# A change to a kernel

A Trainium2 kernel in raw Bass. Each change is traced through the code before it is run; then its result is given, and at the end why.

## The inputs

From the reference program:

~~~python
kernel_name = 'mk_flamingo_gated_d1_seqx_r2_4d47ee'
~~~

The reference program's inputs, by name, type and shape:

~~~text
x: float32 [32, 224, 512]
ctx_1024: float32 [32, 750, 512]
g_xattn: float32 [1]
g_ffn: float32 [1]
L0_xattn_Wq: float32 [512, 512]
L0_xattn_bq: float32 [512]
L0_xattn_Wk: float32 [512, 512]
L0_xattn_bk: float32 [512]
L0_xattn_Wv: float32 [512, 512]
L0_xattn_bv: float32 [512]
L0_xattn_Wo: float32 [512, 512]
L0_xattn_bo: float32 [512]
L0_ffn_Wc: float32 [512, 32, 4]
L0_ffn_bc: float32 [32, 4]
L0_ffn_W1: float32 [32, 4, 512, 32]
L0_ffn_b1: float32 [32, 4, 32]
L0_ffn_W2: float32 [32, 4, 512, 32]
L0_ffn_b2: float32 [32, 4, 512]
~~~

## The kernel

This version passes the check below. Parts that the changes do not touch are left out, as marked.

~~~python
import concourse.bass as bass
from concourse import mybir
from contextlib import ExitStack
import numpy as np
F32 = mybir.dt.float32
F32R = mybir.dt.float32r
F16 = mybir.dt.float16
ALU = mybir.AluOpType
ACT = mybir.ActivationFunctionType
AX = mybir.AxisListType
P = 128
BANK = 512
EPS = 1e-5
UP = 256.0
TIE = 1e-6
def ev(index, per, k=0):
    return per * index + k + 1
class Shapes:
    def __init__(self, x, ctx, wc, w1):
        self.B, self.Q, self.C = x.shape
        self.K = ctx.shape[1]
        self.G, self.S = wc.shape[1:]
        self.ES = self.G * self.S
        self.F = w1.shape[3]
        self.DT = self.C // P
        self.QT = [(0, P), (P, self.Q - P)]
# ... lines 27 to 31 left out
def wait_apart(eng, sem, value, passed):
    eng.wait_ge(sem, value)
    eng.sem_inc(passed, 1)
def attention_and_routing(nc, sh, a, scratch, permT_all):
    B, Q, C, K, DT, KP, KC, QT = sh.B, sh.Q, sh.C, sh.K, sh.DT, sh.KP, sh.KC, sh.QT
    G, NB, ES = sh.G, sh.NB, sh.ES
    SCALE = float(C) ** -0.5
# ... lines 39 to 42 left out
    with ExitStack() as es:
        def sb(name, shape, dt=F32):
            return es.enter_context(nc.sbuf_tensor(name, shape, dt))
        def sem(name):
            return es.enter_context(nc.semaphore(name))
        qkH, qkL = (sb(f"w_qk{h}", [P, DT, C], F32R) for h in "HL")
        woH, woL = (sb(f"w_o{h}", [P, DT, C], F32R) for h in "HL")
        wvoH, wvoL = (sb(f"w_vo{h}", [P, DT, C], F32R) for h in "HL")
        qk_bias = sb("qk_bias", [P, DT])
        key_bias_row = sb("key_bias_row", [P, C])
        key_bias_const = sb("key_bias_const", [P, 1])
        out_bias_row = sb("out_bias_row", [P, C])
        gate = sb("gate", [P, 1])
        wc = sb("wc", [P, DT, ES])
        bc = sb("bc", [P, 1])
        tie = sb("tie", [P, NB, G])
        ident = sb("ident", [P, P])
        minus_half = sb("minus_half", [P, 2])
        mv1, mv2 = (sb(f"mean_var{n}", [P, 2, 2]) for n in (1, 2))
        ctx_raw = [sb(f"ctx_raw{p}", [KP, KC, C]) for p in range(2)]
        x = [sb(f"x{p}", [P, 2, C]) for p in range(2)]
        xn = sb("xn", [P, 2, C])
# ... lines 65 to 70 stand in the diff
        def load_xn(sp, b):
            for q, (q0, n) in enumerate(QT):
# ... lines 73 to 78 stand in the diff
                    return ws.enter_context(nc.sbuf_tensor(name, shape, dt))
# ... lines 80 to 94 stand in the diff
                turned = wsem("wo_turned")
                turned_copied = wsem("wo_turned_copied")
                product = wsem("product_ready")
                split_high, split_low = wsem("weight_high_made"), wsem("weight_low_made")
                high = wsem("high_half_made")
                low = wsem("low_half_made")
                rows = wsem("row_ready")
                rows_out = wsem("row_copied")
                gate_done = wsem("gate_done")
                summed = wsem("bias_summed")
# ... lines 105 to 111 stand in the diff
                                sp.dma_start(cols[:, n, :], a[f"L0_xattn_{name}"].rearrange("(t p) -> p t", p=P)).then_inc(small, 16)
                        sp.dma_start(bo_row[:, :], a["L0_xattn_bo"].rearrange("(o c) -> o c", o=1).broadcast_to([P, C])).then_inc(small, 16)
                        sp.dma_start(g_raw[:, :], a["g_xattn"].rearrange("(o c) -> o c", o=1).broadcast_to([P, 1])).then_inc(small, 16)
                        sp.dma_start(wc[:, :, :], a["L0_ffn_Wc"].rearrange("(t p) e s -> p t (e s)", p=P)).then_inc(small, 16)
                        with nc.allow_non_contiguous_dma(reason="a bias as a column"):
                            sp.dma_start(bc[:, :], a["L0_ffn_bc"].rearrange("e (s o) -> (e s) o", o=1)).then_inc(small, 16)
                        load_xn(sp, 0)
                        load_ctx(sp, 0, 0)
                        load_x(sp, 0, 0)
                        load_ctx(sp, 1, 1)
                        load_x(sp, 1, 1)
                    @block.gpsimd
                    def _(pool):
                        pool.memset(ident[:, :], 0.0).then_inc(iota, 1)
                        pool.memset(minus_half[:, :], -0.5).then_inc(iota, 1)
                        pool.wait_ge(iota, 2)
                        pool.affine_select(out=ident[:, :], in_=ident[:, :], compare_op=ALU.not_equal, fill=1.0,
                                           base=0, pattern=[[-1, P]], channel_multiplier=1).then_inc(iota, 1)
                        for mv in (mv1, mv2):
                            pool.memset(mv[:, :, :], 0.0).then_inc(iota, 1)
# ... lines 132 to 137 stand in the diff
                            (lh, ll), (rh, rl) = lhs, rhs
# ... lines 139 to 145 stand in the diff
                            mm.then_inc(product, 1)
                        for t in range(DT):
                            product_of(4 + t, split["Wq"], split["Wk"], t)
                        pe.wait_ge(iota, 3)
                        pe.wait_ge(loaded["Wo"], 16)
                        for t in range(DT):
                            for o in range(DT):
                                mm = pe.transpose(ps[:, t, o * P:(o + 1) * P], raw["Wo"][:, o, t * P:(t + 1) * P], ident[:, :])
                            mm.then_inc(turned, 1)
                        pe.wait_ge(wide_made, 2)
                        pe.wait_ge(low, DT)
                        for h in range(DT):
                            mm = pe.matmul(ps[:, 5, :], wide[:, 1, h, :], raw["Wq"][:, h, :], start=(h == 0), stop=(h == DT - 1))
                        mm.then_inc(rows, 1)
                        for t in range(DT):
                            for h in range(DT):
                                mm = pe.matmul(ps[:, 6, t:t + 1], raw["Wk"][:, h, t * P:(t + 1) * P], cols[:, 0, h:h + 1],
                                               start=(h == 0), stop=(h == DT - 1))
                        mm.then_inc(rows, 1)
                        for h in range(DT):
                            mm = pe.matmul(ps[:, 7, 0:1], wide[:, 1, h, :], cols[:, 0, h:h + 1], start=(h == 0), stop=(h == DT - 1))
                        mm.then_inc(rows, 1)
                        pe.wait_ge(turned_copied, DT)
                        for h in range(DT):
                            mm = pe.matmul(ps[:, 4, :], wide[:, 0, h, :], woT[:, h, :], start=(h == 0), stop=(h == DT - 1))
                        mm.then_inc(rows, 1)
                        pe.wait_ge(split_low, 3 * DT)
                        pe.wait_ge(low, 2 * DT)
                        for t in range(DT):
# ... lines 175 to 191 stand in the diff
                        for t in range(DT):
                            act.wait_ge(turned, t + 1)
                            act.activation(woH[:, t, :], ps[:, t, :], ACT.Copy).then_inc(high, 1)
# ... lines 195 to 211 stand in the diff
                        product_lows(qkH, qkL, 0, 4)
                        for t in range(DT):
                            dve.wait_ge(high, DT + t + 1)
                            dve.tensor_copy(woT[:, t, :], ps[:, t, :]).then_inc(turned_copied, 1)
                            dve.wait_ge(turned_copied, t + 1)
                            dve.tensor_tensor(woL[:, t, :], woT[:, t, :], woH[:, t, :].bitcast(F32), ALU.subtract).then_inc(low, 1)
                        dve.wait_ge(rows, 4)
                        dve.tensor_tensor(out_bias_row[:, :], ps[:, 4, :], bo_row[:, :], ALU.add).then_inc(summed, 1)
                        dve.wait_ge(summed, 1)
                        dve.wait_ge(gate_done, 1)
                        dve.tensor_scalar(out_bias_row[:, :], out_bias_row[:, :], gate[:, :], None, ALU.mult).then_inc(rows_out, 1)
# ... lines 223 to 228 stand in the diff
        ctxTH, ctxTL = (sb(f"ctxT{h}", [P, DT, K], F32R) for h in "HL")
        xnTH, xnTL = (sb(f"xnT{h}", [P, DT, Q], F32R) for h in "HL")
        atH, atL = (sb(f"at{h}", [P, DT, Q], F32R) for h in "HL")
        probs = sb("probs", [P, 2, K])
        pTH, pTL = (sb(f"probsT{h}", [KP, KC, Q], F32R) for h in "HL")
        oTH, oTL = (sb(f"oT{h}", [P, DT, Q], F32R) for h in "HL")
        xn2 = sb("xn2", [P, 2, C])
        dot_junk = sb("dot_junk", [P, C], F16)
# ... lines 237 to 245 stand in the diff
        total = sb("prob_sum", [P, 2])
        share = sb("gate_over_sum", [P, 2, 2])
        best = sb("best_logit", [P, NB])
        ps = es.enter_context(nc.psum_tensor("ps", [P, 8 * BANK], F32))
        x_out = [sem(f"x_out{p}") for p in range(2)]
        halves_out = sem("halves_out")
        ctxT_ready, ctxT_high, ctxT_low = sem("ctxT_ready"), sem("ctxT_high"), sem("ctxT_low")
        xnT_ready, xnT_high, xnT_low = sem("xnT_ready"), sem("xnT_high"), sem("xnT_low")
        at_ready, at_high, at_low = sem("at_ready"), sem("at_high"), sem("at_low")
        scores_ready, probs_ready = sem("scores_ready"), sem("probs_ready")
        pT_ready, pT_high, pT_low = sem("pT_ready"), sem("pT_high"), sem("pT_low")
        oT_ready, oT_high, oT_low = sem("oT_ready"), sem("oT_high"), sem("oT_low")
        direct_ready, direct_added = sem("direct_ready"), sem("direct_added")
        attended_ready, attended_added = sem("attended_ready"), sem("attended_added")
# ... lines 260 to 270 stand in the diff
        best_found, perm_ready = sem("best_found"), sem("perm_ready")
        def by_part(v):
            return v.rearrange("n (p t) -> n t p", t=DT)
        def bank(n, rows=P, cols=BANK):
            return ps[0:rows, n * BANK:n * BANK + cols]
        FILLS = ([("xnT", n, 1) for n in range(2)] + [("xn2T", n, -1) for n in range(2)] + [("pT", n, 0) for n in range(3)]
                 + [("ctxT", 0, 1), ("logits", 0, -1)] + [("ctxT", n, 1) for n in range(1, 8)])
        FREED = {"xn2T": (xn2T_copied, 2), "ctxT": (ctxT_low, 8), "logits": (logits_read, 1), "pT": (pT_low, 3), "xnT": (xnT_low, 2)}
        def ring(kind, n):
            at = next(f for f, (k, m, _) in enumerate(FILLS) if (k, m) == (kind, n))
            return at, 4 + at % 4
        def exists(step, batch_off):
            if not isinstance(step, int):
                return True
            return 0 <= step + batch_off < B
        def wait_ring(pe, step, kind, n):
            at, _ = ring(kind, n)
            back = 0
            while True:
                at -= 4
                if at < 0:
                    at, back = at + len(FILLS), back + 1
                k, m, off = FILLS[at]
                if isinstance(step, int) and step - back < -1:
                    return
                if not isinstance(step, int) or exists(step - back, off):
                    freed, per = FREED[k]
# ... lines 298 to 304 stand in the diff
                one(1, 1)
            pairs = max((B - 4) // 2, 0)
            if pairs:
                with eng.Fori(1, 1 + pairs) as m:
                    one(2 * m, 0)
                    one(2 * m + 1, 1)
            for s in range(2 + 2 * pairs, B - 1):
                one(s, s % 2)
            one(B - 1, (B - 1) % 2)
            one(B, B % 2)
        def flags(s):
            if not isinstance(s, int):
                return True, True, True, True
            return s >= 1, 0 <= s < B, 0 <= s + 1 < B, s + 2 < B
        def ctx_arrived(b, par):
            return 8 * (b - par) + 16
        def x_arrived(b, par):
            return 16 * (b - par) + 32
        def score_view(q):
            n = QT[q][1]
# ... lines 325 to 327 left out
        with nc.Block() as block:
            @block.sync
            def _(sp):
                def one(s, par):
                    tail, now, nxt, after = flags(s)
                    if tail:
                        t = s - 1
                        o = 1 - par
                        for q, (q0, n) in enumerate(QT):
                            sp.wait_ge(attended_added, ev(t, 2, q))
                            sp.dma_start(scratch["x2"][t, q0:q0 + n, :], x[o][0:n, q, :]).then_inc(x_out[o], 16)
                    if now and after:
                        sp.wait_ge(ctxT_ready, ev(s, 8, 7))
                        sp.wait_ge(ctx_low, ev(s, KC, KC - 1))
                        load_ctx(sp, s + 2, par)
                    if tail and nxt:
                        sp.wait_ge(x_out[o], 16 * (t - o) + 32)
                        sp.wait_ge(xn2_ready, ev(t, 2, 1))
                        load_x(sp, s + 1, o)
                    if tail:
                        for q, (q0, n) in enumerate(QT):
                            sp.wait_ge(half_low, ev(t, 2, q))
                            sp.dma_start(scratch["halves"][t, q0:q0 + n], halves[0:n, q, :, :, :]).then_inc(halves_out, 16)
                    if nxt and after:
                        sp.wait_ge(xnT_ready, ev(s + 1, 2, 1))
                        sp.wait_ge(keydot, ev(s + 1, 2, 1))
                        load_xn(sp, s + 2)
                    if isinstance(s, int) and s == B:
                        for o in range(2):
                            sp.wait_ge(x_out[o], 32 * (B // 2 if B % 2 == 0 else (B + 1 - o) // 2))
                        sp.wait_ge(halves_out, 32 * B)
                steps(sp, one)
            @block.gpsimd
# ... lines 361 to 380 stand in the diff
                            pool.tensor_tensor(ctxL[:, c, :], ctx_raw[1 - par][:, c, :], ctxH[:, c, :].bitcast(F32),
                                               ALU.subtract).then_inc(ctx_low, 1)
                steps(pool, one)
            @block.scalar
            def _(act):
                def one(s, par):
                    tail, now, nxt, _ = flags(s)
                    t, f = s - 1, s + 1
                    def exps(q):
                        n = QT[q][1]
                        act.wait_ge(shift_ready, ev(s, 2, q))
                        if not isinstance(s, int) or s >= 1:
                            act.wait_ge(pT_ready, ev(s - 1, 3, 2))
                        act.activation(probs[0:n, q, :].rearrange("p (a b) -> p a b", b=KH), score_view(q),
                                       ACT.Exp, bias=shift[0:n, q, 1:2], scale=SCALE,
                                       accum_out=total[0:n, q:q + 1]).then_inc(probs_ready, 1)
                    def high_pair(dst, kind, b, per, n, ready, done, rows=P):
                        act.wait_ge(ready, ev(b, per, n))
                        _, bk = ring(kind, n)
                        act.activation(dst[:, 2 * n:2 * n + 2, :], bank(bk, rows, 2 * Q).rearrange("p (a q) -> p a q", a=2),
                                       ACT.Copy).then_inc(done, 1)
# ... lines 402 to 406 left out
                    def ctxT_highs(ns):
                        for n in ns:
                            act.wait_ge(ctxT_ready, ev(f, 8, n))
                            _, bk = ring("ctxT", n)
                            act.activation(ctxTH[:, n // 2, n % 2 * KH:n % 2 * KH + KH], bank(bk, P, KH), ACT.Copy).then_inc(ctxT_high, 1)
                    def oT_highs(h):
                        act.wait_ge(oT_ready, ev(s, 2, h))
                        act.activation(oTH[:, 2 * h:2 * h + 2, :], bank(2 + h, P, 2 * Q).rearrange("p (a q) -> p a q", a=2),
                                       ACT.Copy).then_inc(oT_high, 1)
# ... lines 416 to 422 left out
                    if tail:
                        if not isinstance(s, int) or t >= 1:
                            act.wait_ge(halves_out, 32 * t)
                        for q, (_, n) in enumerate(QT):
                            act.wait_ge(xn2_ready, ev(t, 2, q))
                            act.activation(halves[0:n, q, :, 0, :], by_part(xn2[0:n, q, :]), ACT.Copy, scale=UP).then_inc(half_high, 1)
# ... lines 429 to 454 left out
                    if nxt:
                        act.wait_ge(ctx_in[1 - par], ctx_arrived(f, 1 - par))
                        for c in range(KC):
                            act.activation(ctxH[:, c, :], ctx_raw[1 - par][:, c, :], ACT.Copy).then_inc(ctx_high, 1)
                steps(act, one)
            @block.vector
            def _(dve):
                def one(s, par):
# ... lines 463 to 465 left out
                    if tail:
                        for q, (_, n) in enumerate(QT):
# ... lines 468 to 470 left out
                            dve.scalar_tensor_tensor(xt[0:n, q, :], bank(2 + q, n), share[0:n, q, 1:2], xt[0:n, q, :],
                                                     ALU.mult, ALU.add).then_inc(attended_added, 1)
                            dve.wait_ge(attended_added, ev(t, 2, q))
                            dve.bn_stats(st2[0:n, q, :], xt[0:n, q, :]).then_inc(stats2, 1)
                        for q, (_, n) in enumerate(QT):
                            wait_apart(dve, stats2, ev(t, 2, q), passed_dve)
                            dve.bn_aggr(mv2[0:n, q, :], st2[0:n, q, :]).then_inc(meanvar2, 1)
                    def maxes(q):
                        n = QT[q][1]
# ... lines 480 to 483 left out
                        dve.tensor_scalar(shift[0:n, q, 0:1], top[0:n, q:q + 1], kb[0:n, q, 1:2], -SCALE, ALU.add, ALU.mult).then_inc(shift_part, 1)
                        dve.wait_ge(shift_part, ev(s, 2, q))
                        dve.scalar_tensor_tensor(shift[0:n, q, 1:2], kb[0:n, q, 1:2], SCALE, shift[0:n, q, 0:1],
                                                 ALU.mult, ALU.add).then_inc(shift_ready, 1)
                    def low_pair(lo, hi, kind, b, per, n, high, done, rows=P):
# ... lines 489 to 491 left out
                        dve.tensor_tensor(lo[:, at, :], bank(bk, rows, 2 * Q).rearrange("p (a q) -> p a q", a=2),
                                          hi[:, at, :].bitcast(F32), ALU.subtract).then_inc(done, 1)
                    def at_lows(h):
                        dve.wait_ge(at_high, ev(f, 4, 2 * h + 1))
                        for m in (2 * h, 2 * h + 1):
                            ins = dve.scalar_tensor_tensor(atL[:, m, :], bank(h)[:, m % 2 * Q:m % 2 * Q + Q], qk_bias[:, m:m + 1],
                                                           atH[:, m, :].bitcast(F32), ALU.add, ALU.subtract)
                        ins.then_inc(at_low, 1)
                    def ctxT_lows(ns):
                        for n in ns:
# ... lines 502 to 504 left out
                            dve.tensor_tensor(ctxTL[:, n // 2, at], bank(bk, P, KH), ctxTH[:, n // 2, at].bitcast(F32),
                                              ALU.subtract).then_inc(ctxT_low, 1)
                    def oT_lows(h):
                        dve.wait_ge(oT_high, ev(s, 2, h))
                        at = slice(2 * h, 2 * h + 2)
                        dve.tensor_tensor(oTL[:, at, :], bank(2 + h, P, 2 * Q).rearrange("p (a q) -> p a q", a=2),
                                          oTH[:, at, :].bitcast(F32), ALU.subtract).then_inc(oT_low, 1)
                    def add_direct(q):
                        n = QT[q][1]
                        dve.wait_ge(direct_ready, ev(f, 2, q))
                        dve.wait_ge(bias_added, ev(f, 2, q))
                        dve.scalar_tensor_tensor(xf[0:n, q, :], bank(q, n), gate[0:n, :], xf[0:n, q, :],
                                                 ALU.mult, ALU.add).then_inc(direct_added, 1)
                    if now:
                        maxes(0)
                    if tail:
                        dve.wait_ge(rstd2, ev(t, 1))
# ... lines 522 to 524 left out
                        for q, (_, n) in enumerate(QT):
                            dve.tensor_scalar(xn2[0:n, q, :], xt[0:n, q, :], mv2[0:n, q, 0:1], rs2[0:n, q:q + 1],
                                              ALU.subtract, ALU.mult).then_inc(xn2_ready, 1)
# ... lines 528 to 530 left out
                    if tail:
                        for q, (_, n) in enumerate(QT):
                            dve.wait_ge(half_high, ev(t, 2, q))
                            dve.wait_ge(xn2_ready, ev(t, 2, q))
                            dve.scalar_tensor_tensor(halves[0:n, q, :, 1, :], by_part(xn2[0:n, q, :]), UP, halves[0:n, q, :, 0, :],
                                                     ALU.mult, ALU.subtract).then_inc(half_low, 1)
                    if now:
                        maxes(1)
                    if nxt:
                        at_lows(0)
                        for q, (_, n) in enumerate(QT):
                            dve.wait_ge(xn_ready, ev(f, 2, q))
                            if q:
                                dve.wait_ge(keydot, ev(f, 2, q - 1))
                            dve.tensor_tensor_reduce(out=dot_junk[0:n, :], in0=xn[0:n, q, :], in1=key_bias_row[0:n, :],
                                                     scale=1.0, scalar=0.0, op0=ALU.mult, op1=ALU.add,
                                                     accum_out=kb[0:n, q, 0:1]).then_inc(keydot, 1)
                        at_lows(1)
                        for q, (_, n) in enumerate(QT):
                            dve.wait_ge(keydot, ev(f, 2, q))
                            dve.tensor_scalar(kb[0:n, q, 1:2], kb[0:n, q, 0:1], key_bias_const[0:n, :], None, ALU.add).then_inc(keybias, 1)
# ... lines 552 to 557 left out
                    if tail:
                        dve.wait_ge(logits_ready, ev(t, 1))
                        _, bk = ring("logits", 0)
                        dve.scalar_tensor_tensor(logits[:, 0, :, :], bank(bk, P, Q).rearrange("p (n t) -> p n t", t=G), bc[:, 0:1],
                                                 tie[:, :, :], ALU.add, ALU.add).then_inc(logits_read, 1)
                        dve.wait_ge(logits_read, ev(t, 1))
                        dve.tensor_reduce(best[:, :], logits[:, 0, :, :], AX.X, ALU.max).then_inc(best_found, 1)
                        dve.wait_ge(best_found, ev(t, 1))
                        dve.tensor_tensor(permT_all[:, bass.ds(t * Q, Q)].rearrange("p (n t) -> p n t", t=G), logits[:, 0, :, :],
                                          best[:, :].unsqueeze(2).broadcast_to([P, NB, G]), ALU.is_equal).then_inc(perm_ready, 1)
                    if nxt:
                        ctxT_lows(range(1, 4))
                    if now:
                        for q, (_, n) in enumerate(QT):
                            dve.wait_ge(probs_ready, ev(s, 2, q))
                            dve.reciprocal(share[0:n, q, 0:1], total[0:n, q:q + 1]).then_inc(recip, 1)
                        for q, (_, n) in enumerate(QT):
                            dve.wait_ge(recip, ev(s, 2, q))
                            dve.tensor_scalar(share[0:n, q, 1:2], share[0:n, q, 0:1], gate[0:n, :], None, ALU.mult).then_inc(share_ready, 1)
                        oT_lows(0)
# ... lines 578 to 596 stand in the diff
            @block.tensor
            def _(pe):
                def three(out, lhs, rhs, first, last):
                    (lh, ll), (rh, rl) = lhs, rhs
                    pe.matmul(out, lh, rl, start=first, stop=False)
                    pe.matmul(out, ll, rh, start=False, stop=False)
                    return pe.matmul(out, lh, rh, start=False, stop=last)
                def ctx_turn(f, s, par, ns):
                    for n in ns:
                        wait_ring(pe, s, "ctxT", n)
                        _, bk = ring("ctxT", n)
                        for j in range(3):
                            c = n % 2 * 3 + j
                            mm = pe.transpose(bank(bk)[:, j * KP:(j + 1) * KP], ctx_raw[1 - par][:, c, n // 2 * P:(n // 2 + 1) * P],
                                              ident[0:KP, 0:KP])
                        mm.then_inc(ctxT_ready, 1)
                def turn_tokens(src, kind, s, done):
                    for h in range(2):
                        wait_ring(pe, s, kind, h)
                        _, bk = ring(kind, h)
                        for d in (2 * h, 2 * h + 1):
                            for q, (q0, n) in enumerate(QT):
# ... lines 619 to 621 left out
                def one(s, par):
                    tail, now, nxt, _ = flags(s)
                    t, f = s - 1, s + 1
                    def scores(q):
                        q0, n = QT[q]
# ... lines 627 to 644 left out
                    def out_tile(bk, q, lhs, rhs, done):
                        q0, n = QT[q]
# ... lines 647 to 654 left out
                    if nxt:
                        pe.wait_ge(xn_ready, ev(f, 2, 1))
                        turn_tokens(xn, "xnT", s, xnT_ready)
# ... lines 658 to 671 left out
                    if now:
                        pe.wait_ge(probs_ready, ev(s, 2, 1))
                        for n in range(3):
                            wait_ring(pe, s, "pT", n)
                            _, bk = ring("pT", n)
                            for j, c in enumerate((2 * n, 2 * n + 1)):
                                for q, (q0, rows) in enumerate(QT):
# ... lines 679 to 719 left out
def experts_up(nc, sh, a, scratch, permT_all):
    ES, F, N, DT, C = sh.ES, sh.F, sh.N, sh.DT, sh.C
# ... lines 722 to 732 left out
    with ExitStack() as es:
        def sb(name, shape, dt=F32):
            return es.enter_context(nc.sbuf_tensor(name, shape, dt))
        def sem(name):
            return es.enter_context(nc.semaphore(name))
# ... lines 738 to 769 left out
        with nc.Block() as block:
# ... lines 771 to 788 left out
                def one(k, par):
                    if not first(k, 1):
                        sp.wait_ge(up_done, ev(k - 2, DT, DT - 1))
                    if not first(k):
                        load_w1(k, par)
                        store(k - 1, 1 - par)
# ... lines 795 to 803 left out
            def _(pool):
# ... lines 805 to 810 left out
                def one(k, par):
                    for f in range(FILLS):
                        if first(k):
                            pool.wait_ge(perm_copied, min((f + 1) * FT, TT))
                        if not first(k, 1):
                            pool.wait_ge(gathered, ev(k - 2, PER, (DT - 1) * FILLS + f))
                        ts = slice(f * FT, (f + 1) * FT)
                        pool.tensor_tensor(pick[par][:, ts, :, :], perm[:, ts, bass.ds(k * EB, EB)].unsqueeze(3).broadcast_to([P, FT, EB, GP]),
                                           pieces[:, :].unsqueeze(1).unsqueeze(1).broadcast_to([P, FT, EB, GP]), ALU.mult).then_inc(pick_made, 1)
                blocks(pool, one)
            def evacuate(eng, which, k, parts):
                for t in parts:
                    for f in range(FILLS):
# ... lines 824 to 831 left out
                        if which == 0:
                            eng.activation(dst, src, ACT.Copy, scale=1.0 / UP).then_inc(moved[0], 1)
                        else:
                            eng.tensor_scalar(dst, src, 1.0 / UP, None, ALU.mult).then_inc(moved[1], 1)
            @block.scalar
            def _(act):
                def one(k, par):
                    evacuate(act, 0, k, range(1))
                    if not first(k):
                        relu(k - 1, 1 - par)
                    evacuate(act, 0, k, range(1, DT))
# ... lines 843 to 860 left out
                def one(k, par):
                    evacuate(dve, 1, k, range(DT))
# ... lines 863 to 907 left out
                def one(k, par):
                    for t in range(DT):
                        gather(k, par, t)
                        if t > 0:
                            up(k, par, t - 1)
                        elif not first(k):
                            up(k - 1, 1 - par, DT - 1)
                blocks(pe, one)
                up(BLKS - 1, 1, DT - 1)
def experts_down(nc, sh, a, scratch, out):
    ES, F, N, DT, C, G = sh.ES, sh.F, sh.N, sh.DT, sh.C, sh.G
# ... lines 919 to 923 left out
    QW = C // 4
    HW = C // 2
# ... lines 926 to 934 left out
    with ExitStack() as es:
        def sb(name, shape, dt=F32):
            return es.enter_context(nc.sbuf_tensor(name, shape, dt))
        def sem(name):
            return es.enter_context(nc.semaphore(name))
        w2T = sb("w2T", [P, NJ, C])
# ... lines 941 to 947 left out
        b2H, b2L = (sb(f"b2{h}", [P, C], F32R) for h in "HL")
# ... lines 949 to 979 left out
        with nc.Block() as block:
# ... lines 981 to 1018 left out
                def one(k):
                    here, before = parts(k)
                    if before:
                        pairs(k - 1, 1)
                    if here and not (known(k) and k + 1 >= NBLK):
                        sp.wait_ge(wide_made, ev(k, FQ, FQ - 1))
                        load_hidden(k + 1)
                        sp.wait_ge(perm_cast, ev(k, 1))
                        load_choices(k + 1)
                    if here:
                        pairs(k, 0)
# ... lines 1030 to 1033 left out
            def _(pool):
                make_masks(nc, pool, pieces, masks)
                pool.wait_ge(masks, 3)
                def one(k):
                    if not parts(k)[0]:
                        return
                    pool.wait_ge(hid_in, 16 * ev(k, 1))
                    for g in range(FQ):
                        if not (known(k) and k == 0):
                            pool.wait_ge(down, ev(k - 1, 4 * FQ, 3 * FQ + g))
                        at = slice(g * JG, (g + 1) * JG)
                        pool.tensor_tensor(wide[:, at, :, :], hid[:, at, :].unsqueeze(2).broadcast_to([P, JG, 4, GB]),
                                           pieces[:, :].unsqueeze(1).unsqueeze(3).broadcast_to([P, JG, 4, GB]), ALU.mult).then_inc(wide_made, 1)
                blocks(pool, one)
            @block.scalar
            def _(act):
# ... lines 1050 to 1052 left out
                act.activation(b2H[:, :], b2, ACT.Copy).then_inc(b2_high, 1)
                def one(k):
                    here, _ = parts(k)
                    if not here:
                        return
                    for q in range(4):
                        for g in range(FQ):
                            act.wait_ge(down, ev(k, 4 * FQ, q * FQ + g))
                            if g == 0 and not (known(k) and k == 0 and q < 2):
                                act.wait_ge(turned, ev(k, 4, q - 2) if q >= 2 else ev(k - 1, 4, q + 2))
                            act.activation(stage[:, q % 2, g * JG:(g + 1) * JG, :], ps[:, g % RING, :].rearrange("p (j d) -> p j d", j=JG),
                                           ACT.Copy).then_inc(staged, 1)
                        if q == 1:
                            act.wait_ge(choices_in, 16 * ev(k, 1))
                            if not (known(k) and k == 0):
                                act.wait_ge(summed, ev(pair(k - 1, 1, PAIRS - 1), 1))
                            act.activation(permR[:, :], choices[:, :], ACT.Copy).then_inc(perm_cast, 1)
                blocks(act, one)
            @block.vector
            def _(dve):
# ... lines 1073 to 1080 left out
                dve.tensor_tensor(b2L[:, :], b2, b2H[:, :].bitcast(F32), ALU.subtract).then_inc(b2_low, 1)
# ... lines 1082 to 1093 left out
                def add(k, h):
                    for i in range(PAIRS):
# ... lines 1096 to 1098 left out
                        dve.scalar_tensor_tensor(xt, sum_bank(i), gate[:, 0:1], xt, ALU.mult, ALU.add).then_inc(added, 1)
                def one(k):
                    here, before = parts(k)
                    if here:
                        turn(k, 0)
                    if before:
                        add(k - 1, 1)
                    if here:
                        turn(k, 1)
                        if known(k) and k == 0:
                            turn_w2(3)
                        turn(k, 2)
                        add(k, 0)
                        turn(k, 3)
# ... lines 1113 to 1151 left out
                def one(k):
                    here, before = parts(k)
                    if here:
                        downs(k, 0)
                    if before:
                        sums(k - 1, 1)
                    if here:
                        downs(k, 1)
                        downs(k, 2)
                        sums(k, 0)
                        downs(k, 3)
                blocks(pe, one)
def flamingo_gated(nc, a, out):
    sh = Shapes(a["x"], a["ctx_1024"], a["L0_ffn_Wc"], a["L0_ffn_W1"])
    scratch = {
        "x2": nc.dram_tensor("x2_scratch", [sh.B, sh.Q, sh.C], F32, kind="Internal").ap(),
# ... lines 1168 to 1192 left out
~~~

## The check

Each version is built for the chip and then run in the instruction-level simulator with its race detector on. The run must end, and the outputs must be finite and agree with the reference within bounds. A version can fail by a data race, a semaphore race, a deadlock, NaN or inf, wrong values, a read of memory that it has not written, or a refusal by the build. The simulator fills memory that was never written with NaN and refuses most reads of bytes that still belong to an earlier tile.

## Change 1, to the kernel above

~~~diff
--- before.py
+++ after.py
@@ -65,6 +65,10 @@
         ctx_in = [sem(f"ctx_in{p}") for p in range(2)]
         x_in = [sem(f"x_in{p}") for p in range(2)]
         xn_in = sem("xn_in")
+        st1 = sb("bn_stats1", [P, 2, 6])
+        ve1, rs1 = sb("var_eps1", [P, 2]), sb("rstd1", [P, 2])
+        stats1, meanvar1, vareps1, rstd1, xn_ready = (sem(n) for n in ("stats1", "meanvar1", "vareps1", "rstd1", "xn_ready"))
+        passed_dve, passed_pool = sem("passed_by_dve"), sem("passed_by_pool")
         def load_x(sp, b, par):
             for q, (q0, n) in enumerate(QT):
                 sp.dma_start(x[par][0:n, q, :], x_d[b, q0:q0 + n, :]).then_inc(x_in[par], 16)
@@ -73,6 +77,23 @@
                 sp.dma_start(xn[0:n, q, :], x_d[b, q0:q0 + n, :]).then_inc(xn_in, 16)
         def load_ctx(sp, b, par):
             sp.dma_start(ctx_raw[par][:, :, :], ctx_v[b]).then_inc(ctx_in[par], 16)
+        def x_stats(dve, b):
+            dve.wait_ge(xn_in, 32 * b + 32)
+            for q, (_, n) in enumerate(QT):
+                dve.bn_stats(st1[0:n, q, :], xn[0:n, q, :]).then_inc(stats1, 1)
+            for q, (_, n) in enumerate(QT):
+                wait_apart(dve, stats1, ev(b, 2, q), passed_dve)
+                dve.bn_aggr(mv1[0:n, q, :], st1[0:n, q, :]).then_inc(meanvar1, 1)
+        def x_normalise(dve, b):
+            dve.wait_ge(rstd1, ev(b, 1))
+            for q, (_, n) in enumerate(QT):
+                dve.tensor_scalar(xn[0:n, q, :], xn[0:n, q, :], mv1[0:n, q, 0:1], rs1[0:n, q:q + 1],
+                                  ALU.subtract, ALU.mult).then_inc(xn_ready, 1)
+        def rstd(pool, b, meanvar, mv, ve, vareps, rs, rs_sem):
+            wait_apart(pool, meanvar, ev(b, 2, 1), passed_pool)
+            pool.tensor_scalar(ve[:, :], mv[:, :, 1], EPS, 1.0, ALU.add, ALU.mult).then_inc(vareps, 1)
+            wait_apart(pool, vareps, ev(b, 1), passed_pool)
+            pool.tensor_tensor(rs[:, :], ve[:, :], minus_half[:, 0:2], ALU.pow).then_inc(rs_sem, 1)
         def weights():
             with ExitStack() as ws:
                 def wb(name, shape, dt=F32):
@@ -80,15 +101,15 @@
                 def wsem(name):
                     return ws.enter_context(nc.semaphore(name))
                 raw = {n: wb(f"raw_{n}", [P, DT, C]) for n in ("Wq", "Wk", "Wv", "Wo")}
-                SPLIT = ("Wq", "Wk", "Wv")
-                split = {n: [wb(f"{n}_{h}", [P, DT, C], F32R) for h in "HL"] for n in SPLIT}
+                split = {n: [wb(f"{n}_{h}", [P, DT, C], F32R) for h in "HL"] for n in ("Wq", "Wk", "Wv")}
                 cols = wb("bias_cols", [P, 3, DT])
                 wide = wb("bias_wide", [P, 2, DT, P])
                 woT = wb("woT", [P, DT, C])
                 bo_row = wb("bo_row", [P, C])
                 g_raw = wb("g_raw", [P, 1])
                 ps = ws.enter_context(nc.psum_tensor("ps_weights", [P, 8, BANK], F32))
-                loaded = {n: wsem(f"{n}_loaded") for n in raw}
+                qk_loaded = [wsem(f"Wq_Wk_loaded{h}") for h in range(DT)]
+                loaded = {n: wsem(f"{n}_loaded") for n in ("Wo", "Wv")}
                 small = wsem("small_loaded")
                 iota = wsem("constants_made")
                 wide_made = wsem("wide_made")
@@ -105,7 +126,10 @@
                 with nc.Block() as block:
                     @block.sync
                     def _(sp):
-                        for n in ("Wq", "Wk", "Wo", "Wv"):
+                        for h in range(DT):
+                            for n in ("Wq", "Wk"):
+                                sp.dma_start(raw[n][:, h, :], a[f"L0_xattn_{n}"][h * P:(h + 1) * P, :]).then_inc(qk_loaded[h], 16)
+                        for n in ("Wo", "Wv"):
                             sp.dma_start(raw[n][:, :, :], a[f"L0_xattn_{n}"].rearrange("(t p) c -> p t c", p=P)).then_inc(loaded[n], 16)
                         for n, name in enumerate(("bq", "bk", "bv")):
                             with nc.allow_non_contiguous_dma(reason="a bias as columns"):
@@ -132,6 +156,7 @@
                         ties = np.linspace(0.0, TIE, G, dtype=np.float32)
                         for t in range(G):
                             pool.memset(tie[:, :, t], float(ties[t])).then_inc(iota, 1)
+                        rstd(pool, 0, meanvar1, mv1, ve1, vareps1, rs1, rstd1)
                     @block.tensor
                     def _(pe):
                         def product_of(bank, lhs, rhs, t):
@@ -139,7 +164,7 @@
                             at = slice(t * P, (t + 1) * P)
                             for h in range(DT):
                                 if lhs is split["Wq"] and t == 0:
-                                    pe.wait_ge(split_low, DT + h + 1)
+                                    pe.wait_ge(split_low, 2 * (h + 1))
                                 pe.matmul(ps[:, bank, :], lh[:, h, at], rl[:, h, :], start=(h == 0), stop=False)
                                 pe.matmul(ps[:, bank, :], ll[:, h, at], rh[:, h, :], start=False, stop=False)
                                 mm = pe.matmul(ps[:, bank, :], lh[:, h, at], rh[:, h, :], start=False, stop=(h == DT - 1))
@@ -175,17 +200,17 @@
                             product_of(t, split["Wv"], (woH, woL), t)
                     @block.scalar
                     def _(act):
-                        def highs(name):
-                            act.wait_ge(loaded[name], 16)
-                            for t in range(DT):
-                                act.activation(split[name][0][:, t, :], raw[name][:, t, :], ACT.Copy).then_inc(split_high, 1)
                         def product_highs(dst, first, bank):
                             for t in range(DT):
                                 act.wait_ge(product, first + t + 1)
                                 act.activation(dst[:, t, :], ps[:, bank + t, :], ACT.Copy).then_inc(high, 1)
-                        highs("Wq")
-                        highs("Wk")
-                        highs("Wv")
+                        for h in range(DT):
+                            act.wait_ge(qk_loaded[h], 32)
+                            for name in ("Wq", "Wk"):
+                                act.activation(split[name][0][:, h, :], raw[name][:, h, :], ACT.Copy).then_inc(split_high, 1)
+                        act.wait_ge(loaded["Wv"], 16)
+                        for h in range(DT):
+                            act.activation(split["Wv"][0][:, h, :], raw["Wv"][:, h, :], ACT.Copy).then_inc(split_high, 1)
                         act.wait_ge(small, 16 * 7)
                         act.activation(gate[:, :], g_raw[:, :], ACT.Tanh).then_inc(gate_done, 1)
                         product_highs(qkH, 0, 4)
@@ -195,17 +220,15 @@
                         product_highs(wvoH, DT, 0)
                     @block.vector
                     def _(dve):
-                        def lows(number):
-                            hi, lo = split[SPLIT[number]]
-                            for t in range(DT):
-                                dve.wait_ge(split_high, number * DT + t + 1)
-                                dve.tensor_tensor(lo[:, t, :], raw[SPLIT[number]][:, t, :], hi[:, t, :].bitcast(F32), ALU.subtract).then_inc(split_low, 1)
                         def product_lows(hi, lo, first, bank):
                             for t in range(DT):
                                 dve.wait_ge(high, first + t + 1)
                                 dve.tensor_tensor(lo[:, t, :], ps[:, bank + t, :], hi[:, t, :].bitcast(F32), ALU.subtract).then_inc(low, 1)
-                        for number in range(3):
-                            lows(number)
+                        in_order = [(name, h) for h in range(DT) for name in ("Wq", "Wk")] + [("Wv", h) for h in range(DT)]
+                        for number, (name, h) in enumerate(in_order):
+                            hi, lo = split[name]
+                            dve.wait_ge(split_high, number + 1)
+                            dve.tensor_tensor(lo[:, h, :], raw[name][:, h, :], hi[:, h, :].bitcast(F32), ALU.subtract).then_inc(split_low, 1)
                         dve.wait_ge(small, 16 * 7)
                         for n, col in enumerate((2, 1)):
                             dve.tensor_copy(wide[:, n, :, :], cols[:, col, :].unsqueeze(2).broadcast_to([P, DT, P])).then_inc(wide_made, 1)
@@ -223,6 +246,8 @@
                         dve.tensor_copy(key_bias_row[:, :], ps[:, 5, :]).then_inc(rows_out, 1)
                         dve.tensor_copy(qk_bias[:, :], ps[:, 6, 0:DT]).then_inc(rows_out, 1)
                         dve.tensor_copy(key_bias_const[:, :], ps[:, 7, 0:1]).then_inc(rows_out, 1)
+                        x_stats(dve, 0)
+                        x_normalise(dve, 0)
                         product_lows(wvoH, wvoL, 2 * DT, 0)
         weights()
         ctxH, ctxL = (sb(f"ctx{h}", [KP, KC, C], F32R) for h in "HL")
@@ -237,9 +262,8 @@
         halves = sb("token_halves", [P, 2, DT, 2, P], F16)
         xn2T = sb("xn2T", [P, DT, Q])
         logits = sb("logits", [P, 2, NB, G])
-        st1, st2 = (sb(f"bn_stats{n}", [P, 2, 6]) for n in (1, 2))
-        ve1, ve2 = (sb(f"var_eps{n}", [P, 2]) for n in (1, 2))
-        rs1, rs2 = (sb(f"rstd{n}", [P, 2]) for n in (1, 2))
+        st2 = sb("bn_stats2", [P, 2, 6])
+        ve2, rs2 = sb("var_eps2", [P, 2]), sb("rstd2", [P, 2])
         kb = sb("query_key_bias", [P, 2, 2])
         top = sb("row_max", [P, 2])
         shift = sb("exp_shift", [P, 2, 2])
@@ -260,11 +284,9 @@
         xn2T_ready, xn2T_copied = sem("xn2T_ready"), sem("xn2T_copied")
         logits_ready, logits_read = sem("logits_ready"), sem("logits_read")
         ctx_high, ctx_low = sem("ctx_high"), sem("ctx_low")
-        stats1, meanvar1, vareps1, rstd1, xn_ready = (sem(n) for n in ("stats1", "meanvar1", "vareps1", "rstd1", "xn_ready"))
         stats2, meanvar2, vareps2, rstd2, xn2_ready = (sem(n) for n in ("stats2", "meanvar2", "vareps2", "rstd2", "xn2_ready"))
         keydot, keybias = sem("keydot"), sem("keybias")
         bias_added = sem("bias_added")
-        passed_dve, passed_pool = sem("passed_by_dve"), sem("passed_by_pool")
         rowmax, shift_part, shift_ready = sem("rowmax"), sem("shift_part"), sem("shift_ready")
         recip, share_ready = sem("recip"), sem("share_ready")
         half_high, half_low = sem("half_high"), sem("half_low")
@@ -298,7 +320,6 @@
                     pe.wait_ge(freed, ev(step - back + off, per, m))
                     return
         def steps(eng, one):
-            one(-2, 0)
             one(-1, 1)
             one(0, 0)
             if B > 2:
@@ -361,20 +382,15 @@
             def _(pool):
                 def one(s, par):
                     tail, now, nxt, after = flags(s)
-                    def rstd(b, meanvar, mv, ve, vareps, rs, rs_sem):
-                        wait_apart(pool, meanvar, ev(b, 2, 1), passed_pool)
-                        pool.tensor_scalar(ve[:, :], mv[:, :, 1], EPS, 1.0, ALU.add, ALU.mult).then_inc(vareps, 1)
-                        wait_apart(pool, vareps, ev(b, 1), passed_pool)
-                        pool.tensor_tensor(rs[:, :], ve[:, :], minus_half[:, 0:2], ALU.pow).then_inc(rs_sem, 1)
                     if tail:
-                        rstd(s - 1, meanvar2, mv2, ve2, vareps2, rs2, rstd2)
+                        rstd(pool, s - 1, meanvar2, mv2, ve2, vareps2, rs2, rstd2)
                     if nxt:
                         pool.wait_ge(x_in[1 - par], x_arrived(s + 1, 1 - par))
                         for q, (_, n) in enumerate(QT):
                             xv = x[1 - par][0:n, q, :]
                             pool.tensor_tensor(xv, xv, out_bias_row[0:n, :], ALU.add).then_inc(bias_added, 1)
                     if after:
-                        rstd(s + 2, meanvar1, mv1, ve1, vareps1, rs1, rstd1)
+                        rstd(pool, s + 2, meanvar1, mv1, ve1, vareps1, rs1, rstd1)
                     if nxt:
                         for c in range(KC):
                             pool.wait_ge(ctx_high, ev(s + 1, KC, c))
@@ -578,19 +594,11 @@
                     if nxt:
                         ctxT_lows(range(4, 8))
                     if after:
-                        dve.wait_ge(xn_in, 32 * g + 32)
-                        for q, (_, n) in enumerate(QT):
-                            dve.bn_stats(st1[0:n, q, :], xn[0:n, q, :]).then_inc(stats1, 1)
-                        for q, (_, n) in enumerate(QT):
-                            wait_apart(dve, stats1, ev(g, 2, q), passed_dve)
-                            dve.bn_aggr(mv1[0:n, q, :], st1[0:n, q, :]).then_inc(meanvar1, 1)
+                        x_stats(dve, g)
                     if now:
                         oT_lows(1)
                     if after:
-                        dve.wait_ge(rstd1, ev(g, 1))
-                        for q, (_, n) in enumerate(QT):
-                            dve.tensor_scalar(xn[0:n, q, :], xn[0:n, q, :], mv1[0:n, q, 0:1], rs1[0:n, q:q + 1],
-                                              ALU.subtract, ALU.mult).then_inc(xn_ready, 1)
+                        x_normalise(dve, g)
                     if nxt:
                         add_direct(1)
                 steps(dve, one)
~~~

### Trace

1. The hunks in order.
- Hunk 1 allocates `st1`, `ve1`, `rs1`, the five semaphores of the first normalisation and `passed_dve`, `passed_pool` before `weights()`.
- Hunk 2 adds `x_stats`, `x_normalise` and an outer `rstd(pool, ...)`.
- Hunk 3 drops `SPLIT` and replaces two of the `loaded` semaphores by `qk_loaded[h]`.
- Hunk 4 loads Wq and Wk in row blocks of 128.
- Hunk 5 appends `rstd(pool, 0, meanvar1, mv1, ...)` to Pool's weights program.
- Hunk 6 changes a PE wait to `2 * (h + 1)`.
- Hunks 7 and 8 reorder the high and low splits.
- Hunk 9 puts `x_stats(dve, 0)` and `x_normalise(dve, 0)` in Vector's weights program.
- Hunks 10 and 11 remove the later allocations.
- Hunk 12 drops `one(-2, 0)`.
- Hunks 13 and 14 call the moved helpers.

2. Row-block loads. With DT = 4 (four blocks of a 512-wide C), `raw[n][:, h, :]` takes rows `h*P:(h+1)*P`, which is the same layout as `"(t p) c -> p t c"`. Each `qk_loaded[h]` gets two DMAs of 16, and Scalar does `act.wait_ge(qk_loaded[h], 32)`. 32 needs the full count of both, so two DMAs sharing a semaphore do no harm. Every name still used in `loaded` ("Wo", "Wv") exists. This closes.

3. Split counts. Scalar's order is Wq0, Wk0, Wq1, Wk1, ..., Wk3, Wv0..Wv3, giving `split_high` 1 to 12. Vector's `in_order` is the same list, and it waits for `number + 1`: 1 for Wq0, 2 for Wk0, 8 for Wk3, 9 for Wv0. PE's wait for h = 0 is 2, covering Wq0 and Wk0; h = 3 gives 8. The later `pe.wait_ge(split_low, 3 * DT)` is 12, the total. PE's reads of `raw["Wq"]` and `raw["Wk"]` come after `split_low` 8, hence after the loads. The count is consistent.

4. Is the removed step `one(-2, 0)` fully replaced? `flags(-2)` gives tail False, now False, nxt (0 <= -1) False, after True. SP's after branches also require now or nxt, so they are skipped. Pool's part was `rstd(0, ...)`, and Vector's was the statistics and normalisation with g = 0. Both are now in the weights block. `xn_ready` ends at 2 there, and PE's `pe.wait_ge(xn_ready, ev(f, 2, 1))` at s = -1 (f = 0) is 2. The next use, g = 1, waits for `xn_in` 64, `stats1` 3 and 4, and `rstd1` 2. The numbers continue without a gap.

5. Deadlock in the weights block. Vector waits `xn_in` 32, from two SP DMAs issued by `load_xn(sp, 0)` with no wait in the printed SP code before them. It runs both `bn_stats` (stats1 = 2) and both `bn_aggr` (meanvar1 = 2). Pool then passes its wait for 2, makes `vareps1` 1 and `rstd1` 1, and Vector continues to `product_lows(wvoH, wvoL, 2 * DT, 0)`. PE and Scalar need nothing from Vector after `turned_copied`, the `low` values from woL and earlier work to finish the last products. No cycle appears.

6. New writer of `mv1` in this block. Pool's program holds:
`for mv in (mv1, mv2): pool.memset(mv[:, :, :], 0.0).then_inc(iota, 1)`.
In the earlier version that memset was in the weights block and `bn_aggr` in a later block. Now `dve.bn_aggr(mv1[0:n, q, :], st1[0:n, q, :])` is in the same block. The question is what orders Pool's memset before Vector's write of the same bytes.

Pool's `iota` increments: ident memset 1, minus_half memset 2, affine_select 3, mv1 memset 4, mv2 memset 5, then the tie memsets. A wait that covers the mv1 memset must ask for at least 4.

Vector's waits in the weights program, all printed once the hunks are joined, are `split_high`, `small`, `high`, `turned_copied`, `rows`, `summed`, `gate_done`, then `xn_in` and `stats1`. None is `iota`.

7. A transitive path might still close it. `rows` 4 comes from PE, and PE has `pe.wait_ge(iota, 3)`. Three is met by the ident memset, the minus_half memset and the affine_select, so the fourth increment is not covered. PE's other waits are `split_low`, `loaded["Wo"]`, `wide_made`, `low` and `turned_copied`, none from Pool. Scalar waits on `qk_loaded`, `loaded["Wv"]`, `small`, `product`, `turned` and `high`, and `gate_done` therefore carries nothing from Pool. SP's printed lines carry no wait on Pool. `xn_in` comes from DMAs that Pool never gates. So there is no chain from the memset to `bn_aggr`.

The Trainium skill's architecture overview says that engines are independent and synchronise only through semaphores, and that unsynchronised access to the same memory is a hazard. Time makes the memset almost surely land first, since Vector reaches `bn_aggr` only after the Wq and Wk products and `rows` 4, but that is not an ordering. The pair is a write-after-write on partitions 0 to 127 of `mv1` with q = 0, and on the first Q - 128 partitions with q = 1.

8. The reverse order on Pool: `rstd` reads `mv[:, :, 1]` on all 128 partitions, including for q = 1 any partitions above Q - 128 that only the memset wrote. Its `wait_apart(pool, meanvar, 2, passed_pool)` orders Vector's writes, not Pool's own memset. `minus_half`, by contrast, is covered by `pool.wait_ge(iota, 2)`. Core k keeps the same 16 partitions on both instructions, so the Trainium skill's GPSIMD warning about other cores does not bite here; the memset read is a lesser second suspicion.

9. Remaining places. The engine operands are unchanged in kind: `bn_stats`, `bn_aggr` and `tensor_scalar` on Vector, and the Pool operations with SBUF inputs only. In-place `xn` waits on `rstd1`, which follows both `bn_aggr`, which follow both reads by `bn_stats`. `st1`, `ve1` and `rs1` add 64 bytes per partition to the weights phase before padding, so no space sum is needed. Two more weights semaphores (six for four) stay small beside those the main block opens later.

10. Weighing. The arithmetic and the counts come out right, and finite correct values would be expected from the timing. The main lost ordering is that of the block's end between Pool's memset of `mv1` and Vector's `bn_aggr`. It is absent on every schedule, so a detector that works from semaphore order should report it while the weights block runs, before any output is compared. The forecast is a data race on `mv1`; the remaining chance is that the detector accepts the pair.

Verdict before the run: it fails with a data race (chance of passing: 17 in 100).

### Result

The version failed with a data race.

~~~text
RaceCondition: Single-core race (core 0)
WRITE(mean_var1) without proper synchronization with prior op WRITE(mean_var1) which is Pool instruction #9, but this WRITE is only synchronized with Pool instructions through #8.
Prior Instruction I-85 :  PL Memset out=[dt.float32@mean_var1_set:[[4, 128], [1, 4]]] mode=Const constant=0  update:S[constants_made]++1
Current Instruction I-389 : DVE BNStatsAggregate out=[dt.float32@mean_var1_set:[[4, 128], [1, 2]]] in=[dt.float32@bn_stats1_set:[[12, 128], [1, 6]]]  update:S[meanvar1]++1
~~~

## Trying a fix

Steps 6 and 7 found it: I-85 is Pool's `mv1` memset, Pool instruction #9 and fourth `iota` increment; I-389 is Vector's `bn_aggr`, covered through #8 only. Vector needs `iota` 4 before `x_stats(dve, 0)`; through `meanvar1` this also orders Pool's read in step 8.

~~~diff
--- before.py
+++ after.py
@@ -247,4 +247,5 @@
                         dve.tensor_copy(qk_bias[:, :], ps[:, 6, 0:DT]).then_inc(rows_out, 1)
                         dve.tensor_copy(key_bias_const[:, :], ps[:, 7, 0:1]).then_inc(rows_out, 1)
+                        dve.wait_ge(iota, 4)
                         x_stats(dve, 0)
                         x_normalise(dve, 0)
~~~

The fourth increment belongs to the `mv1` memset, so both `bn_aggr` writes now follow it, and Pool's `rstd` follows them. Pool reaches that increment before it waits on `meanvar1`, so no cycle arises. The uncounted increments follow on Pool, as they do behind PE's wait for 3. No memory is added. What remains is a fault that the race hid in the later block, whose left-out lines cannot be checked. Chance of passing: 90 in 100.

The patched version passed the check.

The run, which was on the simulator only, confirms that one wait closes the order. The patch cures the fault: Vector's first statistics now follow Pool's `mv1` memset. It keeps every part of the change and gives up only the freedom to start those statistics before Pool's fourth `iota` increment. The `mv2` memset needs nothing here, since the printed lines first write `mv2` elsewhere in the later block. No hunk was tested alone.

## Why change 1 failed

The deciding rule is that of the Trainium skill's architecture overview: engines synchronise only through semaphores. A wait orders only the increments that its count includes and the work ordered before them, and PE's `pe.wait_ge(iota, 3)` stops one increment short.

In the passing kernel the statistics ran in the later block, so the end of the weights block stood between the two writes.

The order is absent on a chip as well. Damage would need the memset to land after `bn_aggr`, zeroing the statistics. A long PE chain lies between Pool's third `iota` increment and `bn_aggr`, so actual harm is unclear and not run.

The trace in hindsight. Steps 6 and 7 decided it. One detail of step 7 is false: Scalar does not wait on `high`, it only increments it. Its wait on `turned` does carry PE's `iota` 3, so `gate_done` carries nothing from Pool only because Scalar issues it before that wait. The conclusion of the step stands. Step 6's list of Vector's waits is also incomplete: it leaves out `rstd1`, in `x_normalise`. That wait does come from Pool, but it stands after both `bn_aggr`, so it cannot order the `mv1` memset before them. The recounted figures hold: `split_high` 12, `xn_ready` 2, `xn_in` 64, 64 added bytes.

Step 8's second suspicion does not survive in the patched version: `meanvar1` 2 now follows Vector's wait for `iota` 4, so Pool's read of `mv1` is ordered after the memset as well.

The patched version differs from the failing one by the one wait, which settles the doubts on load counts, deadlock and the dropped `one(-2, 0)` as far as the simulator checks them. Step 5's claim about SP rested on its printed lines.

To carry over. When work moves from a later block into an earlier one, find every access to its buffers that the block's end used to order before it, initialising writes above all. Check that each moved read or write that conflicts with such an access is still ordered after it. Where a semaphore carries that order, directly or through other engines, its awaited count must include the increment of that access or of an instruction ordered after it.
